# A change to a kernel

A Trainium2 kernel in raw Bass. Each change is traced through the code before it is run; then its result is given, and at the end why.

## The inputs

From the reference program:

~~~python
kernel_name = 'mk_flamingo_gated_d2_seqx_r4_c6ae40'
~~~

The reference program's inputs, by name, type and shape:

~~~text
x: float32 [16, 128, 512]
ctx_512: float32 [16, 128, 128]
g_xattn: float32 [2]
g_ffn: float32 [2]
L0_xattn_Wq: float32 [2048, 512]
L0_xattn_w_kc_q: float32 [16, 128, 384]
L0_xattn_w_kc_kv: float32 [16, 128, 128]
L0_xattn_W_qr: float32 [16, 384, 64]
L0_xattn_W_kr: float32 [16, 128, 64]
L0_xattn_Wo: float32 [512, 2048]
L0_ffn_Wr: float32 [512, 8]
L0_ffn_br: float32 [8]
L0_ffn_W1: float32 [512, 2048]
L0_ffn_b1: float32 [2048]
L0_ffn_W2: float32 [2048, 512]
L0_ffn_b2: float32 [512]
L0_ffn_A1: float32 [8, 16, 512]
L0_ffn_B1: float32 [8, 2048, 16]
L0_ffn_A2: float32 [8, 16, 2048]
L0_ffn_B2: float32 [8, 512, 16]
L1_xattn_Wq: float32 [512, 512]
L1_xattn_Wkv_expand: float32 [1024, 128]
L1_xattn_Wout: float32 [512, 512]
L1_ffn_U: float32 [8, 512, 64]
L1_ffn_V: float32 [8, 64, 512]
L1_ffn_W1: float32 [512, 512]
L1_ffn_b1: float32 [512]
L1_ffn_W2: float32 [512, 8]
L1_ffn_b2: float32 [8]
~~~

## The kernel

This version passes the check below. Parts that the changes do not touch are left out, as marked.

~~~python
from contextlib import ExitStack
import numpy as np
import concourse.bass as bass
from concourse import mybir
ALU = mybir.AluOpType
ACT = mybir.ActivationFunctionType
AX = mybir.AxisListType.X
F32 = mybir.dt.float32
FR = mybir.dt.float32r
BF16 = mybir.dt.bfloat16
U32 = mybir.dt.uint32
NT = 2048
# ... lines 13 to 17 left out
SC3 = float(1.0 / np.sqrt(np.float32(32)))
# ... lines 19 to 21 left out
    def mark(self, key):
        self.n += 1
        assert self.at.setdefault(key, self.n) == self.n, key
        return self.sem, self.by
# ... lines 26 to 34 left out
    def mark(self, key):
        return self.count.mark((self.name, key))
    def __getitem__(self, key):
        return self.count[self.name, key]
class Psum:
    def __init__(self, on_pe, banks):
        self.on_pe, self.banks = on_pe, banks
        self.place, self.before, self.last, self.reader = {}, {}, [None] * 8, {}
    def take(self, key, bank):
        self.place[key], self.before[key], self.last[bank] = bank, self.last[bank], key
        return self.banks[bank]
    def ap(self, key):
        return self.banks[self.place[key]]
# ... lines 48 to 52 left out
    def full(self, key):
        return self.on_pe["full", key]
    def drain(self, key, reader):
        self.reader[key] = reader
        return reader.mark(("read", key))
    def drained(self, key):
        return self.reader[key]["read", key] if key in self.reader else (self.on_pe.sem, 0)
class Ring:
    def __init__(self, banks):
        self.banks, self.n = banks, 0
    def next(self):
        self.n += 1
        return self.banks[(self.n - 1) % len(self.banks)]
class Nothing:
    def then_inc(self, sem, by):
        return self
class Engine:
    def __init__(self, e):
        self.e, self.had = e, {}
    def wait_ge(self, sem, n):
        if self.e is not None and self.had.get(id(sem), 0) < n:
            self.e.wait_ge(sem, n)
            self.had[id(sem)] = n
    def matmul(self, o, w, x, start, stop):
        return self.e.matmul(o, w, x, start=start, stop=stop, skip_group_check=True) if self.e else Nothing()
    def transpose(self, o, x, ident):
        return self.e.transpose(o, x, ident) if self.e else Nothing()
    def act(self, o, x, func, **kw):
        return self.e.activation(o, x, func, **kw) if self.e else Nothing()
    def copy(self, o, x):
        return self.e.tensor_copy(o, x) if self.e else Nothing()
    def tt(self, o, a, b, op):
        return self.e.tensor_tensor(out=o, in0=a, in1=b, op=op) if self.e else Nothing()
    def ts(self, o, a, s1, s2, op0, op1):
        if self.e is None:
            return Nothing()
        if op1 is None:
            return self.e.tensor_scalar(out=o, in0=a, scalar1=s1, scalar2=None, op0=op0)
        return self.e.tensor_scalar(out=o, in0=a, scalar1=s1, scalar2=s2, op0=op0, op1=op1)
# ... lines 92 to 115 left out
def build(nc, i, out):
    ctx = ExitStack()
    with ctx:
# ... lines 119 to 127 left out
        on_pe, on_act, on_dve, on_pool = (sig(n) for n in ("on_pe", "on_act", "on_dve", "on_pool"))
        ps = Psum(on_pe, [ctx.enter_context(nc.psum_tensor(f"bank{k}", [128, 512], F32)) for k in range(8)])
# ... lines 130 to 134 left out
        idb = sb("idb", [128, 128], BF16)
        mkb = sb("mkb", [128, 128], BF16)
# ... lines 137 to 141 left out
        mv = sb("mv", [128, 2, 4, 2], F32)
        ve = sb("ve", [128, 2, 4], F32)
        rstd = sb("rstd", [128, 2, 4], F32)
        st12 = ExitStack()
        MSK = sb("MSK", [128, 2, 512], F32)
# ... lines 147 to 207 left out
        Q3, K3 = MSK[:, 0, :], MSK[:, 1, :]
# ... lines 209 to 241 left out
        d_xf = [sig(f"d_xf{k}", 16) for k in range(4)]
        t_xf = [sig(f"t_xf{k}", 16) for k in range(4)]
        d_x4 = [sig(f"d_x4{k}", 16) for k in range(8)]
        t_x4 = [sig(f"t_x4{k}", 16) for k in range(8)]
# ... lines 246 to 258 stand in the diff
            xr_before[key] = held[-5] if len(held) >= 5 else None
            held.append(key)
        def after1(m):
            return (0, m + 1) if m + 1 < NM else (1, 0)
        def after2(m):
            return (1, m + 1) if m + 1 < NM else (2, 0)
        def after3(m):
            return (2, m + 1) if m + 1 < NM else (3, 0)
        for tb in range(4):
            xr_take("ln", 0, 0, tb)
        for m in range(NM):
            for tb in range(4):
                xr_take("ln", *after1(m), tb)
            for tb in range(4):
                xr_take("fin", 0, m, tb)
        for m in range(NM):
            for tb in range(4):
                xr_take("ln", *after2(m), tb)
# ... lines 277 to 279 left out
        xr_take("ln", 2, 1, 0)
        def ln3_tiles(u):
            m, g = divmod(u, 4)
            of = after3(m) if g < 3 else ((2, m + 2) if m + 2 < NM else (3, 0))
            return [(*of, tb) for tb in ((1, 2), (3,), (), (0,))[g]] if u < 15 else []
        for u in range(16):
            for tile in ln3_tiles(u):
                xr_take("ln", *tile)
            if u % 4 == 2 and u // 4 + 1 < NM:
                xr_take("cx", u // 4 + 1)
# ... lines 290 to 295 stand in the diff
            return d_xr[xr_at[key]][key]
        def xr_free(*key):
            old = xr_before[key]
            if old is None:
                return d_xr[0].sem, 0
            if old[0] == "ln":
# ... lines 302 to 353 left out
        def wo_at(u):
            m, g = divmod(u, 4)
            if g == 3 and m >= 1:
                return [(m - 1, 0)]
            if g == 0 and m >= 2:
                return [(m - 2, 1), (m - 2, 2)]
# ... lines 360 to 372 stand in the diff
                return pe.matmul(o, w[0], x[0], False, stop)
            def ln_turn(ph, m, tb, bank):
                key = "lnT", ph, m, tb
# ... lines 376 to 382 stand in the diff
            def kv_turn(m):
                k = ps.take(("kvT", m), ring4.next())
                pe.wait_ge(*ps.free(("kvT", m)))
                pe.wait_ge(*kvr_ok[m])
# ... lines 387 to 389 left out
            def prep_a(p):
                kq = sKq.rearrange("p (h c k) -> p h c k", h=2, c=3)
                wr = sWr.rearrange("p (h c r) -> p h c r", h=2, c=3)
                k = ps.take(("M", p), ring4.next())
# ... lines 394 to 400 left out
            def prep_b(p):
                wo = sWo.rearrange("p (h n) -> p h n", h=2)
                kc = sKc.rearrange("p (h d) -> p h d", h=2)
                for h in range(2):
                    k = ps.take(("G", p, h), ring4.next())
# ... lines 406 to 410 left out
                k = ps.take(("A", p), ring4.next())
# ... lines 412 to 419 left out
            def q1(u):
                m, p = divmod(u, 8)
                hi, lo = GA[p]
                k = ps.take(("q", u), ring4.next())
# ... lines 424 to 430 left out
            def k1(u):
# ... lines 432 to 434 left out
                k = ps.take(("k", u), ring4.next())
# ... lines 436 to 439 left out
            def scores1(u):
                ks = [ps.take(("s", u, j), ring4.next()) for j in range(2)]
# ... lines 442 to 445 left out
                for b in range(4):
                    s = slice(128 * b, 128 * b + 128)
                    for j in range(2):
                        ins = pe.matmul(ks[j][:, s], Q[64 * j:64 * j + 64, s], K[64 * j:64 * j + 64, s], True, True)
                        if b == 3:
                            ins.then_inc(*ps.fill(("s", u, j)))
            def turn1(u):
                for half in range(2):
                    k = ps.take(("pt", u, half), ring4.next())
# ... lines 455 to 460 left out
            def pv1(u):
# ... lines 462 to 464 left out
                for half in range(2):
                    key = "pv", u, half
                    k = ps.take(key, ring4.next())
# ... lines 468 to 476 left out
            def wo1(u, half):
                m, p = divmod(u, 8)
                for b in (2 * half, 2 * half + 1):
                    if p == 0:
                        ps.take(("acc", m, b), b)
# ... lines 482 to 492 left out
            def router_mm(m, bank):
                k = ps.take(("rl", m), bank)
# ... lines 495 to 501 left out
            def router_t1(m, bank):
                k = ps.take(("t1", m), bank)
# ... lines 504 to 508 left out
            def router_turn(m, bank):
                k = ps.take(("rt", m), bank)
# ... lines 511 to 546 left out
            for u in range(NU + 3):
# ... lines 548 to 573 left out
                if u == 31:
                    router_mm(0, ring4.next())
                    router_t1(0, ring4.next())
                if u == 32:
                    router_turn(0, ring4.next())
                if u == 33:
                    masks_a(0, [ring4.next() for _ in range(3)])
            def stA0(F):
                f = F % 16
                h1, l1 = FB[f][0], FB[f][1]
                k = ps.take(("z1", F), 6 + F % 2)
# ... lines 585 to 597 left out
            def stB(F):
                k = ps.take(("z2", F), ps.place["z1", F])
# ... lines 600 to 603 left out
            def stCu(F):
# ... lines 605 to 607 left out
                if f == 0:
                    ps.take(("u4", m), 4)
                    ps.take(("u5", m), 5)
# ... lines 611 to 618 left out
            def stCm(F, tbs):
# ... lines 620 to 622 left out
                for b in tbs:
                    s = slice(128 * b, 128 * b + 128)
                    if f == 0:
                        ps.take(("acc2", m, b), b)
# ... lines 627 to 630 left out
            def tail_mm(m):
                pe.wait_ge(*ms2_ok[m])
# ... lines 633 to 639 left out
            for F in range(NF):
# ... lines 641 to 652 left out
                elif f == 14:
# ... lines 654 to 656 left out
                    ln_turn(*after2(m), 0, 6 + F % 2)
                    stCu(F - 1)
                    ln_turn(*after2(m), 1, 6 + F % 2)
                    stCm(F - 1, range(4))
                    ln_turn(*after2(m), 2, 6 + F % 2)
                else:
                    stB(F)
                    stCu(F - 1)
                    ln_turn(*after2(m), 3, 6 + (F - 1) % 2)
# ... lines 666 to 684 left out
            def cx_turn(m):
                src = xr_ap("cx", m)
                k = ps.take(("cxT", m), ring3.next())
# ... lines 688 to 693 left out
            def v3(m):
                for b in range(4):
                    s = slice(128 * b, 128 * b + 128)
                    k = ps.take(("v3", m, b), ring3.next())
                    pe.wait_ge(*ps.free(("v3", m, b)))
# ... lines 699 to 708 stand in the diff
                for c in range(4):
# ... lines 710 to 728 stand in the diff
                    s = slice(128 * b, 128 * b + 128)
                    for j in range(4):
# ... lines 731 to 748 stand in the diff
                    pe.wait_ge(*ps.drained(("v3", m, b)))
                for b in range(4):
                    for j in range(4):
                        h = 4 * g + j
                        ins = pe.matmul(k[32 * j:32 * j + 32, 128 * b:128 * b + 128], V3[:, b, 32 * h:32 * h + 32],
                                        PT3[:, 512 * j + 128 * b:512 * j + 128 * b + 128], True, True)
                ins.then_inc(*ps.fill(("av", u)))
            def wo3(m, b):
                s = slice(128 * b, 128 * b + 128)
                OT = OT2[m % 2]
                k = ps.take(("w3", m, b), ring3.next())
                pe.wait_ge(*ps.free(("w3", m, b)))
                for g in range(4):
                    pe.wait_ge(*ps.drained(("av", 4 * m + g)))
                    pe.wait_ge(*p3_ok["O", g])
                    ins = mm3(k[:, :], (OT[:, 0, g, s], OT[:, 1, g, s]), G3[g]["O"], g == 0, g == 3)
                ins.then_inc(*ps.fill(("w3", m, b)))
            def h4(m, ebs, ring):
                for eb in ebs:
                    k = ps.take(("h4", m, eb), ring.next())
                    pe.wait_ge(*ps.free(("h4", m, eb)))
                    pe.wait_ge(*ps.drained(("lnT", 3, m, 3)))
                    pe.wait_ge(*w4_ok["E", eb])
# ... lines 772 to 775 left out
            def logits_a(m):
                k = ps.take(("lt", m), ring8.next())
# ... lines 778 to 784 left out
            def logits_b(m):
                k = ps.take(("lg", m), ring8.next())
                pe.wait_ge(*ps.free(("lg", m)))
                pe.wait_ge(*ps.drained(("lt", m)))
# ... lines 789 to 822 stand in the diff
            for b in range(1, 4):
                wo3(3, b)
            def vx4(m, tb):
                k = ps.take(("vx", m, tb), ring8.next())
                pe.wait_ge(*ps.free(("vx", m, tb)))
                pe.wait_ge(*w4_ok["V", 3])
# ... lines 829 to 832 left out
            def turn4(m, tb):
                k = ps.take(("vt", m, tb), ring8.next())
# ... lines 835 to 839 left out
            def out4(m, tb):
                k = ps.take(("o4", m, tb), ring8.next())
                pe.wait_ge(*ps.free(("o4", m, tb)))
                pe.wait_ge(*ps.drained(("vt", m, tb)))
                pe.wait_ge(*w4_ok["U", 3])
# ... lines 845 to 848 left out
            for m in range(NM):
                more = m + 1 < NM
                if m:
# ... lines 852 to 856 left out
                    if more:
                        ln_turn(3, m + 1, 0, ring8.next())
                for tb in range(5):
# ... lines 860 to 863 left out
                    if more and tb < 4 and (tb >= 1 or m == 0):
                        ln_turn(3, m + 1, tb, ring8.next())
# ... lines 866 to 869 left out
        def scalar(ac):
            def hi_of(key, o, x):
                return ac.act(o, x, ACT.Copy).then_inc(*hi_ok.mark(key))
            def xt_free(ph, m):
# ... lines 874 to 879 left out
                if ph == 2:
                    return (tl_ok["x", 3] if m == 0 else cm_ok[63] if m == 1 else ps.full(("q3", 4 * (m - 2) + 3)))
                return ps.full(("q3", 4 * (m + 2) + 3)) if m < 2 else ps.full(("vx", m - 2, 3))
            def ln_turn(ph, m, tb):
                key = "lnT", ph, m, tb
                v = xv(xt_of(ph, m))[:, 0, :, 128 * tb:128 * tb + 128]
                ac.wait_ge(*ps.full(key))
                if tb == 0:
                    ac.wait_ge(*xt_free(ph, m))
                hi_of(key, v, ps.ap(key)[:, :].rearrange("p (c t) -> p c t", c=4))
# ... lines 890 to 900 left out
            def scores1(u):
                for j in range(2):
# ... lines 903 to 908 left out
                    for b in range(4):
                        c = 512 * j + 128 * b
                        ins = ac.act(Pb[:, c:c + 128], k[:, 128 * b:128 * b + 128], ACT.Exp, bias=S[:, b:b + 1], scale=1.0,
                                     accum_out=S[:, 4 + b:5 + b])
                    ins.then_inc(*ps.drain(("s", u, j), on_act))
            def q1(u):
# ... lines 915 to 917 left out
                ac.act(Q[:, :], ps.ap(("q", u))[:, :], ACT.Copy).then_inc(*ps.drain(("q", u), on_act))
# ... lines 919 to 932 left out
            def w_hi(f):
                for half in range(2):
# ... lines 935 to 940 left out
                    ac.act(FB[f][2 * half], fl_ap[b], ACT.Copy).then_inc(*fh_ok.mark((f, half)))
            def router_mm(m):
# ... lines 943 to 945 left out
                ac.act(rbc[0:8, :], ps.ap(("rl", m))[0:8, :], ACT.Copy).then_inc(*ps.drain(("rl", m), on_act))
            def router_t1(m):
# ... lines 948 to 952 left out
                ac.act(a1b, ps.ap(("t1", m))[:, :], ACT.Copy).then_inc(*ps.drain(("t1", m), on_act))
            def router(m):
                ac.wait_ge(*rx_ok[m])
                ac.act(rt[:, :, :], rt[:, :, :], ACT.Exp).then_inc(*re_ok.mark(m))
# ... lines 957 to 963 left out
            def masks_a(m):
# ... lines 965 to 968 left out
                ac.act(rbc, ps.ap(("mS", m))[:, :], ACT.Copy).then_inc(*ps.drain(("mS", m), on_act))
# ... lines 970 to 973 left out
            def masks_c(m):
                if m:
                    ac.wait_ge(*ms2_ok[m - 1])
                else:
                    ac.wait_ge(*kvr_ok[3])
                ac.act(MSK[:, 0, :], ps.ap(("mA", m))[:, :], ACT.Copy).then_inc(*ps.drain(("mA", m), on_act))
                ac.act(MSK[:, 1, :], ps.ap(("mR", m))[:, :], ACT.Copy).then_inc(*ps.drain(("mR", m), on_act))
            ac.wait_ge(*d_g[0])
            ac.act(tg[:, :], g4[:, :], ACT.Tanh).then_inc(*c_tg.mark(0))
            for tb in range(4):
                ln_turn(0, 0, tb)
            kv_turn(0)
            prep_b(0)
            for u in range(NU + 3):
# ... lines 988 to 998 left out
                if u < NU and 3 <= p <= 6:
                    ln_turn(*after1(m), p - 3)
# ... lines 1001 to 1017 left out
            def gelu1(F):
# ... lines 1019 to 1024 left out
                ac.act(a1b, ps.ap(("z1", F))[:, :], ACT.Gelu_apprx_tanh, bias=b1c[:, f:f + 1],
                       scale=1.0).then_inc(*ps.drain(("z1", F), on_act))
            def gelu2(F):
# ... lines 1028 to 1033 left out
                ac.act(a2b, ps.ap(("z2", F))[:, :], ACT.Gelu_apprx_tanh, bias=b1c[:, f:f + 1],
                       scale=1.0).then_inc(*ps.drain(("z2", F), on_act))
# ... lines 1036 to 1041 left out
            for F in range(NF):
# ... lines 1043 to 1047 left out
                elif f == 14:
                    gelu1(F + 1)
                    for tb in range(3):
                        ln_turn(*after2(m), tb)
                else:
                    ln_turn(*after2(m), 3)
# ... lines 1054 to 1058 left out
                        masks_a(m + 1)
                    tail(m)
                    if more:
                        masks_b(m + 1)
                        gelu1(F + 1)
# ... lines 1064 to 1073 stand in the diff
                if m:
                    ac.wait_ge(*ps.full(("v3", m - 1, 3)))
                hi_of(("cxT", m), CXT[:, 0, :], ps.ap(("cxT", m))[:, :])
            def v3(m, b):
                ac.wait_ge(*ps.full(("v3", m, b)))
                ac.wait_ge(*(ps.full(("av", 4 * m - 1)) if m else ps.full(("acc2", 3, 3))))
                ac.act(V3[:, b, :], ps.ap(("v3", m, b))[:, :], ACT.Copy).then_inc(*ps.drain(("v3", m, b), on_act))
            def exp3(u, js):
                for j in js:
                    S, k = sm3[:, u % 2, j, :], ps.ap(("s3", u, j))
                    ac.wait_ge(*nb_ok["3", u, j])
                    if u >= 2:
                        ac.wait_ge(*ps.full(("pt3", u - 2, j)))
                    for b in range(4):
# ... lines 1088 to 1094 stand in the diff
                    ac.wait_ge(*ps.full(("av", u - 1)))
                ac.act(PT3[:, 512 * b:512 * b + 512], ps.ap(("pt3", u, b))[:, :],
                       ACT.Copy).then_inc(*ps.drain(("pt3", u, b), on_act))
            def av3(u):
                m, g = divmod(u, 4)
                ac.wait_ge(*ps.full(("av", u)))
                if m >= 2:
                    ac.wait_ge(*ps.full(("w3", m - 2, 3)))
                hi_of(("av", u), OT2[m % 2][:, 0, g, :], ps.ap(("av", u))[:, :])
            def h4(m, ebs):
                for eb in ebs:
                    ac.wait_ge(*ps.full(("h4", m, eb)))
                    if m:
                        ac.wait_ge(*ps.full(("lt", m - 1)))
                    else:
                        ac.wait_ge(*ps.full(("pt3", 14, 3)))
# ... lines 1111 to 1117 stand in the diff
            for u in range(18):
                m, g = divmod(u, 4)
# ... lines 1120 to 1131 stand in the diff
                    turn3(u - 2, 2)
                if values:
# ... lines 1134 to 1139 stand in the diff
                    h4(0, (0, 1) if u == 16 else (2, 3))
                if u < 16 and g:
                    for tb in tiles3(u)[g - 1]:
                        ln_turn(*after3(m), tb)
                if u < 16 and g == 3 and m + 1 < NM:
                    cx_turn(m + 1)
                if u >= 2:
                    av3(u - 2)
            def logits(m):
                ac.wait_ge(*ps.full(("lt", m)))
                ac.wait_ge(*(ps.full(("lg", m - 1)) if m else ps.full(("s3", 15, 3))))
                ac.act(LT, ps.ap(("lt", m))[:, :], ACT.Copy).then_inc(*ps.drain(("lt", m), on_act))
# ... lines 1152 to 1157 left out
            for m in range(NM):
# ... lines 1159 to 1162 left out
                if m and more:
                    ln_turn(3, m + 1, 0)
                ac.wait_ge(*al_in[m])
                ac.act(al[:, :, :], al[:, :, :], ACT.Exp).then_inc(*al_ex.mark(m))
                for tb in range(5):
                    if tb >= 1:
                        turn4(m, tb - 1)
                    if more and tb < 4 and (tb >= 1 or m == 0):
                        ln_turn(3, m + 1, tb)
        def vector(ve_):
            e = ve_
            def lo_of(key, o, x, hi):
                e.wait_ge(*hi_ok[key])
                return e.tt(o, x, hi.bitcast(F32), ALU.subtract)
            def ln_pre(ph, m, tb):
                par = (4 * ph + m) % 2
                if ph == 3 and m:
                    x = X4[:, 4 * (m % 2) + tb, :]
                    e.wait_ge(*d_x4[4 * (m % 2) + tb][m])
                else:
                    x = xr_ap("ln", ph, m, tb)
                    e.wait_ge(*xr_ld("ln", ph, m, tb))
                e.bn_stats(st6[:, tb, :], x).then_inc(*on_dve.step())
                e.wait_ge(*on_dve.now())
                e.bn_aggr(mv[:, par, tb, :], st6[:, tb, :]).then_inc(*on_dve.step())
                e.wait_ge(*on_dve.now())
                e.ts(ve[:, par, tb:tb + 1], mv[:, par, tb, 1:2], EPS, None, ALU.add, None).then_inc(*ve_ok.mark((ph, m, tb)))
            def ln_norm(ph, m, tb):
                par = (4 * ph + m) % 2
                o = xr_ap("ln", ph, m, tb)
                x = X4[:, 4 * (m % 2) + tb, :] if ph == 3 and m else o
                e.wait_ge(*rs_ok[ph, m, tb])
                if ph == 3 and m:
                    e.wait_ge(*xr_free("ln", ph, m, tb))
                e.ts(o, x, mv[:, par, tb, 0:1], rstd[:, par, tb:tb + 1], ALU.subtract,
                     ALU.mult).then_inc(*xn_ok.mark((ph, m, tb)))
            def ln_turn(ph, m, tb):
                key = "lnT", ph, m, tb
                v = xv(xt_of(ph, m))[:, :, :, 128 * tb:128 * tb + 128]
                lo_of(key, v[:, 1], ps.ap(key)[:, :].rearrange("p (c t) -> p c t", c=4), v[:, 0]).then_inc(*ps.drain(key, on_dve))
# ... lines 1203 to 1206 left out
            def prep_a(p):
# ... lines 1208 to 1210 left out
                e.copy(Msb[:, :], ps.ap(("M", p))[:, 0:128]).then_inc(*ps.drain(("M", p), on_dve))
# ... lines 1212 to 1217 left out
            def scores1(u):
                for j in range(2):
# ... lines 1220 to 1226 left out
                    e.ts(S[:, 0:4], S[:, 0:4], -1.0, None, ALU.mult, None).then_inc(*nb_ok.mark((u, j)))
# ... lines 1228 to 1231 left out
            def k1(u):
# ... lines 1233 to 1235 left out
                e.copy(K[:, :], ps.ap(("k", u))[:, :]).then_inc(*ps.drain(("k", u), on_dve))
# ... lines 1237 to 1246 left out
            def final1(m, b):
                o = xr_ap("fin", 0, m, b)
                e.wait_ge(*xr_ld("fin", 0, m, b))
                e.wait_ge(*ps.full(("acc", m, b)))
                e.wait_ge(*c_tg[0])
                e.stt(o, ps.banks[b][:, :], tg[:, 0:1], o, ALU.mult, ALU.add).then_inc(*ps.drain(("acc", m, b), on_dve))
            def router_turn(m):
# ... lines 1254 to 1257 left out
                e.tt(rt[:, :, :], ps.ap(("rt", m))[:, 0:32].rearrange("p (t e) -> p t e", t=4),
                     brb[:, :].unsqueeze(1).to_broadcast([128, 4, 8]), ALU.add).then_inc(*ps.drain(("rt", m), on_dve))
            def router(m):
                par = m % 2
# ... lines 1262 to 1269 left out
                e.tt(rt[:, :, :], rt[:, :, :], bc(S(0), 8), ALU.subtract).then_inc(*rx_ok.mark(m))
                e.wait_ge(*re_ok[m])
# ... lines 1272 to 1303 left out
                e.tt(mB, mB, mA, ALU.subtract).then_inc(*ms_ok.mark(m))
# ... lines 1305 to 1307 left out
            def masks_a(m):
# ... lines 1309 to 1312 left out
                e.tt(a2b, ps.ap(("mA", m))[:, :], a1b, ALU.mult).then_inc(*xA_ok.mark(m))
# ... lines 1314 to 1316 left out
                e.tt(a2b, ps.ap(("mB", m))[:, :], a1b, ALU.mult).then_inc(*ps.drain(("mB", m), on_dve))
# ... lines 1318 to 1328 left out
            for u in range(NU + 3):
                m, p = divmod(u, 8)
                if u < NU and 3 <= p <= 6:
                    ln_norm(*after1(m), p - 3)
# ... lines 1333 to 1347 left out
                if u < NU and 3 <= p <= 6:
                    ln_turn(*after1(m), p - 3)
                if u < NU and 2 <= p <= 5:
                    ln_pre(*after1(m), p - 2)
# ... lines 1352 to 1365 left out
            def split1(F):
# ... lines 1367 to 1376 left out
                e.copy(H[0], a1b).then_inc(*on_dve.step())
                e.wait_ge(*on_dve.now())
                e.tt(H[1], a1b, H[0].bitcast(F32), ALU.subtract).then_inc(*on_dve.step())
            def split2(F):
                H = AHf[F % 2]
                e.wait_ge(*ps.drained(("z2", F)))
                e.copy(H[2], a2b).then_inc(*on_dve.step())
                e.wait_ge(*on_dve.now())
                e.tt(H[3], a2b, H[2].bitcast(F32), ALU.subtract).then_inc(*s2_ok.mark(F))
            def mix(F):
# ... lines 1387 to 1389 left out
                e.tt(a2b, a2b, rbc, ALU.mult).then_inc(*on_dve.step())
# ... lines 1391 to 1393 left out
                e.copy(H[4], a2b).then_inc(*on_dve.step())
                e.wait_ge(*on_dve.now())
                e.tt(H[5], a2b, H[4].bitcast(F32), ALU.subtract).then_inc(*s3_ok.mark(F))
            def tail_x(m):
                for tb in range(4):
                    o = xr_ap("tail", 1, m, tb)
                    e.wait_ge(*xr_ld("tail", 1, m, tb))
                    e.stt(o, b2b, w12c[:, m % 2, tb:tb + 1], o, ALU.mult, ALU.add).then_inc(*tl_ok2.mark((m, tb)))
            def tail_a(m):
                e.wait_ge(*ps.full(("u4", m)))
                e.wait_ge(*ps.drained(("mA", m)))
                e.tt(MSK[:, 0, :], MSK[:, 0, :], ps.banks[4][:, :], ALU.mult).then_inc(*ps.drain(("u4", m), on_dve))
                e.wait_ge(*ps.full(("u5", m)))
                e.wait_ge(*ps.drained(("mR", m)))
                e.tt(MSK[:, 1, :], MSK[:, 1, :], ps.banks[5][:, :], ALU.mult).then_inc(*ps.drain(("u5", m), on_dve))
            def tail_b(m):
# ... lines 1410 to 1412 left out
                lo_of(("tail", m), AHf[1][1], MSK[:, 0, :], AHf[1][0]).then_inc(*ms2_ok.mark(m))
            def tail_out(m):
                for tb in range(4):
                    o = xr_ap("tail", 1, m, tb)
                    e.wait_ge(*tl_ok2[m, tb])
                    e.wait_ge(*ps.full(("acc2", m, tb)))
                    e.stt(o, ps.banks[tb][:, :], w1c[:, m % 2, tb:tb + 1], o, ALU.mult,
                          ALU.add).then_inc(*ps.drain(("acc2", m, tb), on_dve))
            for F in range(NF):
                m, f = divmod(F, 16)
                more = m + 1 < NM
                if 10 <= f <= 13:
                    ln_pre(*after2(m), f - 10)
                if 11 <= f <= 14:
                    ln_norm(*after2(m), f - 11)
                split1(F)
                split2(F)
                if f == 15:
                    ln_turn(*after2(m), 3)
# ... lines 1432 to 1434 left out
                if f == 14:
                    for tb in range(3):
                        ln_turn(*after2(m), tb)
# ... lines 1438 to 1451 left out
            def v3(m):
                for b in (0, 2):
                    e.wait_ge(*ps.full(("v3", m, b)))
                    e.wait_ge(*(ps.full(("av", 4 * m - 1)) if m else ps.full(("acc2", 3, 3))))
                    e.copy(V3[:, b, :], ps.ap(("v3", m, b))[:, :]).then_inc(*ps.drain(("v3", m, b), on_dve))
            def k3(u):
# ... lines 1458 to 1463 stand in the diff
                    e.wait_ge(*nm3_ok[u - 2, j])
                e.minus_max(sm3[:, u % 2, j, 0:4], ps.ap(("s3", u, j))[:, :].rearrange("p (h l) -> p h l", h=4)).then_inc(
# ... lines 1466 to 1472 stand in the diff
                if u:
                    e.wait_ge(*ps.full(("av", u - 1)))
                e.copy(PT3[:, 512 * b:512 * b + 512], ps.ap(("pt3", u, b))[:, :]).then_inc(*ps.drain(("pt3", u, b), on_dve))
            def av3(u):
                m, g = divmod(u, 4)
                OT = OT2[m % 2]
                lo_of(("av", u), OT[:, 1, g, :], ps.ap(("av", u))[:, :], OT[:, 0, g, :]).then_inc(*ps.drain(("av", u), on_dve))
            def final3(m, b):
                e.wait_ge(*d_xf[b][m])
                e.wait_ge(*ps.full(("w3", m, b)))
                e.stt(XF[:, b, :], ps.ap(("w3", m, b))[:, :], tg[:, 2:3], XF[:, b, :], ALU.mult,
                      ALU.add).then_inc(*ps.drain(("w3", m, b), on_dve))
            cx_turn(0)
            k3(0)
            tail_out(NM - 1)
            v3(0)
            for u in range(18):
                m, g = divmod(u, 4)
# ... lines 1491 to 1503 stand in the diff
                    final3(*block)
                if u >= 2:
                    turn3(u - 2, 0)
                    turn3(u - 2, 1)
                if 1 <= u <= 16:
                    inverse(u - 1, 2)
                if 1 < u < 16:
                    k3(u)
                if 1 < u < 16 and g < 3:
                    for tb in tiles3(u)[g]:
                        ln_pre(*after3(m), tb)
                if u < 16 and g:
                    for tb in tiles3(u)[g - 1]:
                        ln_turn(*after3(m), tb)
                if u < 16 and g == 3 and m + 1 < NM:
# ... lines 1519 to 1532 stand in the diff
                    return on_dve.now()
                e.wait_ge(*ps.full(("lg", m)))
                e.wait_ge(*d_c4[3])
                e.tt(al[:, :, :], ps.ap(("lg", m))[:, 0:32].rearrange("p (t k) -> p t k", t=4),
                     b24[:, :].unsqueeze(1).to_broadcast([128, 4, 8]), ALU.add).then_inc(*ps.drain(("lg", m), on_dve))
# ... lines 1538 to 1540 left out
                e.tt(al[:, :, :], al[:, :, :], bc(s4[:, 0, :], 8), ALU.subtract).then_inc(*al_in.mark(m))
                e.wait_ge(*al_ex[m])
# ... lines 1543 to 1546 left out
                a = chain(e.tt(al[:, :, :], al[:, :, :], bc(s4[:, 1, :], 8), ALU.mult))
                return a
            def vx4(m, tb, a):
# ... lines 1550 to 1553 left out
                e.wait_ge(*(ps.full(("vt", (t - 2) // 4, (t - 2) % 4)) if t >= 2 else ps.full(("pt3", 15, 3))))
                e.tt(VX[:, tb % 2, :].rearrange("p (k r) -> p k r", k=8), ps.ap(key)[:, :].rearrange("p (k r) -> p k r", k=8),
                     bc(al[:, tb, :], 64), ALU.mult).then_inc(*ps.drain(key, on_dve))
# ... lines 1557 to 1559 left out
            def out4(m, tb):
# ... lines 1561 to 1563 left out
                e.stt(X4[:, n, :], ps.ap(("o4", m, tb))[:, :], tg[:, 3:4], X4[:, n, :], ALU.mult,
# ... lines 1565 to 1569 left out
            for m in range(NM):
                more = m + 1 < NM
                if more and m:
                    ln_pre(3, m + 1, 0)
                    ln_pre(3, m + 1, 1)
                    ln_norm(3, m + 1, 0)
                    ln_norm(3, m + 1, 1)
                if m:
# ... lines 1578 to 1580 left out
                    if more:
                        ln_turn(3, m + 1, 0)
                if m == 0:
                    ln_pre(3, 1, 0)
                    ln_pre(3, 1, 1)
                for tb in range(5):
                    if more and tb < 4 and (tb >= 2 or m == 0):
                        ln_norm(3, m + 1, tb)
# ... lines 1589 to 1592 left out
                    if more and tb < 4 and (tb >= 1 or m == 0):
                        ln_turn(3, m + 1, tb)
                    if more and tb < 2:
                        ln_pre(3, m + 1, tb + 2)
# ... lines 1597 to 1600 left out
        def gpsimd(e):
            def rstd_of(ph, m, tb):
                par = (4 * ph + m) % 2
                e.wait_ge(*ve_ok[ph, m, tb])
                e.wait_ge(*c_mh[0])
                e.tt(rstd[:, par, tb:tb + 1], ve[:, par, tb:tb + 1], mhalf[:, 0:1], ALU.pow).then_inc(*rs_ok.mark((ph, m, tb)))
            def split(hi, lo, x):
                e.copy(hi, x).then_inc(*on_pool.step())
                e.wait_ge(*on_pool.now())
                return e.tt(lo, x, hi.bitcast(F32), ALU.subtract)
            def kv_rope(m):
                cb = cs[:, 0, :].unsqueeze(1).to_broadcast([128, 4, 128])
                sl = cs[:, 1, 0:64].unsqueeze(1).to_broadcast([128, 4, 64])
                sr = cs[:, 1, 64:128].unsqueeze(1).to_broadcast([128, 4, 64])
# ... lines 1615 to 1619 left out
                e.tt(kvr[:, :, :], kvc[:, :, :], cb, ALU.mult).then_inc(*on_pool.step())
                if m:
                    e.wait_ge(*kvr_ok[m - 1])
                e.tt(tB[:, :, 0:64], kvc[:, :, 64:128], sl, ALU.mult).then_inc(*on_pool.step())
                e.tt(tB[:, :, 64:128], kvc[:, :, 0:64], sr, ALU.mult).then_inc(*kvc_rd.mark(m))
                e.wait_ge(*on_pool.now())
# ... lines 1626 to 1632 left out
            def norm1(u):
                for j in range(2):
                    v = Pb[:, 512 * j:512 * j + 512].rearrange("p (h l) -> p h l", h=4)
                    e.wait_ge(*rc_ok[u, j])
                    e.tt(v, v, bc(sm[:, j, 4:8], 128), ALU.mult).then_inc(*nm_ok.mark((u, j)))
            def router_weights():
                e.wait_ge(*d_sel[0])
                e.copy(SEL[0:24, :, :].rearrange("p a n -> p (a n)"), slots[2][0:24, :]).then_inc(*c_sel.mark(0))
# ... lines 1641 to 1646 left out
            def w_split(f, by_act):
                for half in range(2):
                    b = fl_buf[f, half]
                    hi, lo = FB[f][2 * half], FB[f][2 * half + 1]
                    if by_act:
                        e.wait_ge(*fh_ok[f, half])
                        e.tt(lo, fl_ap[b], hi.bitcast(F32), ALU.subtract).then_inc(*f_ok.mark((f, half)))
# ... lines 1654 to 1692 left out
            for F in range(NF):
# ... lines 1694 to 1696 left out
                for n in pc_step.get(F, ()):
# ... lines 1698 to 1700 left out
                    split(*dst, slots[n % 2][:, 0:w]).then_inc(*p3_ok.mark((kind, g)))
# ... lines 1702 to 1707 left out
            for n in pc_rest:
                kind, g, _, w, dst, last = pieces[n]
                e.wait_ge(*d_slot[n % 2]["p3", n])
                e.wait_ge(*cm_ok[48 + last])
                split(*dst, slots[n % 2][:, 0:w]).then_inc(*p3_ok.mark((kind, g)))
            def norm3(u, j):
# ... lines 1714 to 1719 stand in the diff
                if kind == "U":
                    e.wait_ge(*ps.full(("w3", 2, 3)))
                split(hi, lo, slots[n % 6]).then_inc(*w4_ok.mark((kind, c)))
            for u in range(18):
                m, g = divmod(u, 4)
                if 1 <= u <= 16:
                    for j in range(4):
                        norm3(u - 1, j)
# ... lines 1728 to 1736 stand in the diff
            for n in range(8, 12):
                w4_split(n)
            for m in range(NM - 1):
                for tb in range(4):
                    rstd_of(3, m + 1, tb)
        def sync(e):
            def ln_load(ph, m, tb):
                e.wait_ge(*xr_free("ln", ph, m, tb))
                if ph:
                    e.wait_ge(*stored(ph, m, tb))
                e.dma(xr_ap("ln", ph, m, tb), rows(ph, m, tb)).then_inc(*d_xr[xr_at["ln", ph, m, tb]].mark(("ln", ph, m, tb)))
            def x_load(kind, ph, m, tb):
# ... lines 1749 to 1752 left out
                e.dma(xr_ap(*key), rows(ph, m, tb)).then_inc(*d_xr[xr_at[key]].mark(key))
            def x_store(kind, ph, m, tb, acc):
                key = kind, ph, m, tb
                e.wait_ge(*ps.drained(acc))
                e.dma(rows(ph + 1, m, tb), xr_ap(*key)).then_inc(*t_xr[xr_at[key]].mark(key))
# ... lines 1758 to 1795 left out
            e.dma(idb[:, :], i["identb"]).then_inc(*d_id.mark(1))
            e.dma(mkb[:, :], i["maskb"]).then_inc(*d_id.mark(2))
# ... lines 1798 to 1841 left out
            for F in range(NF):
# ... lines 1843 to 1845 left out
                for n in pc_step.get(F, ()):
                    e.wait_ge(*(p3_ok[pieces[n - 2][0:2]] if n >= 2 else f_ok[f_last[n]]))
# ... lines 1848 to 1860 left out
            for n in pc_rest:
                e.wait_ge(*p3_ok[pieces[n - 2][0:2]])
# ... lines 1863 to 1867 left out
            def x4_load(m):
                for tb in range(4):
                    n = 4 * (m % 2) + tb
                    e.wait_ge(*(t_x4[n][m - 2] if m >= 2 else ps.full(("av", 15))))
# ... lines 1872 to 1891 left out
            for u in range(18):
# ... lines 1893 to 1897 left out
                for n in w4_step.get(u, ()):
                    if n >= 6:
                        e.wait_ge(*w4_ok[w4[n - 6][0:2]])
                    elif n < 2:
                        e.wait_ge(*p3_ok[pieces[12 if n == 0 else 11][0:2]])
# ... lines 1903 to 1948 left out
        ps.last = [None] * 8
# ... lines 1950 to 2033 left out
~~~

## The check

Each version is built for the chip and then run in the instruction-level simulator with its race detector on. The run must end, and the outputs must be finite and agree with the reference within bounds. A version can fail by a data race, a semaphore race, a deadlock, NaN or inf, wrong values, a read of memory that it has not written, or a refusal by the build. The simulator fills memory that was never written with NaN and refuses most reads of bytes that still belong to an earlier tile.

## Change 1, to the kernel above

~~~diff
--- before.py
+++ after.py
@@ -246,13 +246,13 @@
         def kinds(count, names):
             return [Part(count, n) for n in names.split()]
         wo_ok, cu_ok, cm_ok, tl_ok = kinds(on_pe, "wo_ok cu_ok cm_ok tl_ok")
-        c_tg, hi_ok, fh_ok, re_ok, al_ex = kinds(on_act, "c_tg hi_ok fh_ok re_ok al_ex")
+        c_tg, hi_ok, fh_ok, re_ok, al_ex, ex_ok = kinds(on_act, "c_tg hi_ok fh_ok re_ok al_ex ex_ok")
         ve_ok, xn_ok, nb_ok, rc_ok, rx_ok, ms_ok = kinds(on_dve, "ve_ok xn_ok nb_ok rc_ok rx_ok ms_ok")
         xA_ok, TA_ok, TB_ok, s2_ok, s3_ok, t_ok = kinds(on_dve, "xA_ok TA_ok TB_ok s2_ok s3_ok t_ok")
         ms2_ok, tl_ok2, tl_sum, al_in = kinds(on_dve, "ms2_ok tl_ok2 tl_sum al_in")
         c_mh, c_sel, rs_ok, kvc_rd, kvr_ok, kvl_ok = kinds(on_pool, "c_mh c_sel rs_ok kvc_rd kvr_ok kvl_ok")
         wkr_ok, nm_ok, f_ok, wab_ok, ba_ok = kinds(on_pool, "wkr_ok nm_ok f_ok wab_ok ba_ok")
-        p3_ok, w4_ok, nm3_ok = kinds(on_pool, "p3_ok w4_ok nm3_ok")
+        p3_ok, w4_ok, nm3_ok, xp_ok = kinds(on_pool, "p3_ok w4_ok nm3_ok xp_ok")
         xr_at, xr_before, held = {}, {}, []
         def xr_take(*key):
             xr_at[key] = len(held) % 5
@@ -290,6 +290,7 @@
         for m in range(1, NM):
             for tb in range(4):
                 xr_take("ln", 3, m, tb)
+        normed_by_pool = ((2, 1), (2, 2), (2, 3), (3, 0))
         def xr_ap(*key):
             return XR[:, xr_at[key], :]
         def xr_ld(*key):
@@ -360,13 +361,24 @@
             if g == 1 and m >= 2:
                 return [(m - 2, 3)]
             return []
+        def banks3(u):
+            return (4, 5, 6, 7) if u == 1 else (0, 1, 2, 3)
+        def seeded(u):
+            return 7 <= u < 16 and u % 4 != 2
+        def by_vector(u):
+            return (0,) if u % 4 == 1 else (0, 1)
+        mask3 = mkb[:, :].unsqueeze(1).to_broadcast([128, 4, 128])
+        def blocks3(k):
+            return k[:, :].rearrange("p (b l) -> p b l", b=4)
+        def exps_over(u, j):
+            return ex_ok["3", u, j] if seeded(u + 1) else ps.drained(("s3", u, j))
         def h3(t, c):
             return t[:, 512 * c:512 * c + 512]
         def tiles3(u):
             return ((0,), (1, 2), (3,)) if u >= 4 else ((), (0, 1, 2), (3,))
         def tensor(pe):
             ring4, ring8 = Ring((4, 5, 6, 7)), Ring((6, 7, 4, 5, 0, 1, 2, 3))
-            ring3 = Ring((6, 7, 4, 5))
+            ring3, ring2 = Ring((6, 7, 4, 5)), Ring((0, 1, 2, 3, 0, 1, 4, 5, 2, 6))
             def mm3(o, w, x, start, stop):
                 pe.matmul(o, w[1], x[0], start, False)
                 pe.matmul(o, w[0], x[1], False, False)
@@ -376,7 +388,7 @@
                 k = ps.take(key, bank)
                 src = xr_ap("ln", ph, m, tb)
                 pe.wait_ge(*ps.free(key))
-                pe.wait_ge(*xn_ok[ph, m, tb])
+                pe.wait_ge(*(xp_ok if (ph, m) in normed_by_pool else xn_ok)[ph, m, tb])
                 for c in range(4):
                     ins = pe.transpose(k[:, 128 * c:128 * c + 128], src[:, 128 * c:128 * c + 128], ident[:, :])
                 ins.then_inc(*ps.fill(key))
@@ -699,10 +711,10 @@
                     pe.wait_ge(*ps.drained(("cxT", m)))
                     pe.wait_ge(*p3_ok["V", 0])
                     mm3(k[:, :], (CXT[:, 0, s], CXT[:, 1, s]), WV, True, True).then_inc(*ps.fill(("v3", m, b)))
-            def q3(u):
+            def q3(u, ring):
                 m, g = divmod(u, 4)
                 hi, lo = G3[g]["Q"]
-                k = ps.take(("q3", u), ring3.next())
+                k = ps.take(("q3", u), ring.next())
                 pe.wait_ge(*ps.free(("q3", u)))
                 pe.wait_ge(*ps.drained(("lnT", 2, m, 3)))
                 pe.wait_ge(*p3_ok["K", g])
@@ -710,19 +722,19 @@
                     s = slice(128 * c, 128 * c + 128)
                     ins = mm3(k[:, :], (hi[:, s], lo[:, s]), xh(xt_of(2, m), c), c == 0, c == 3)
                 ins.then_inc(*ps.fill(("q3", u)))
-            def k3(u):
+            def k3(u, ring):
                 m, g = divmod(u, 4)
-                k = ps.take(("k3", u), ring3.next())
+                k = ps.take(("k3", u), ring.next())
                 pe.wait_ge(*ps.free(("k3", u)))
                 pe.wait_ge(*ps.drained(("cxT", m)))
                 pe.wait_ge(*p3_ok["K", g])
                 mm3(k[:, :], G3[g]["K"], (CXT[:, 0, :], CXT[:, 1, :]), True, True).then_inc(*ps.fill(("k3", u)))
             def scores3(u):
-                ks = [ps.take(("s3", u, j), j) for j in range(4)]
+                ks = [ps.take(("s3", u, j), banks3(u)[j]) for j in range(4)]
                 for j in range(4):
                     pe.wait_ge(*ps.free(("s3", u, j)))
-                    pe.matmul(ks[j][:, :].rearrange("p (b l) -> p b l", b=4), idb[:, :],
-                              mkb[:, :].unsqueeze(1).to_broadcast([128, 4, 128]), True, False)
+                    if not seeded(u):
+                        pe.matmul(blocks3(ks[j]), idb[:, :], mask3, True, False)
                 pe.wait_ge(*ps.drained(("q3", u)))
                 pe.wait_ge(*ps.drained(("k3", u)))
                 for b in range(4):
@@ -731,18 +743,18 @@
                         ins = pe.matmul(ks[j][:, s], Q3[32 * j:32 * j + 32, s], K3[32 * j:32 * j + 32, s], False, True)
                         if b == 3:
                             ins.then_inc(*ps.fill(("s3", u, j)))
-            def turn3(u):
+            def turn3(u, ring):
                 for b in range(4):
-                    k = ps.take(("pt3", u, b), ring3.next())
+                    k = ps.take(("pt3", u, b), ring.next())
                     pe.wait_ge(*ps.free(("pt3", u, b)))
                     pe.wait_ge(*nm3_ok[u, b])
                     for n in range(4):
                         s = slice(512 * b + 128 * n, 512 * b + 128 * n + 128)
                         ins = pe.transpose(k[:, 128 * n:128 * n + 128], P3[:, u % 2, s], ident[:, :])
                     ins.then_inc(*ps.fill(("pt3", u, b)))
-            def av3(u):
+            def av3(u, ring):
                 m, g = divmod(u, 4)
-                k = ps.take(("av", u), ring3.next())
+                k = ps.take(("av", u), ring.next())
                 pe.wait_ge(*ps.free(("av", u)))
                 for b in range(4):
                     pe.wait_ge(*ps.drained(("pt3", u, b)))
@@ -789,34 +801,35 @@
                 for tb in range(4):
                     ins = pe.matmul(k[:, 8 * tb:8 * tb + 8], LT[:, 128 * tb:128 * tb + 128], sel4[:, :], True, True)
                 ins.then_inc(*ps.fill(("lg", m)))
-            q3(0)
+            q3(0, ring3)
             cx_turn(0)
             tail_mm(NM - 1)
-            k3(0)
+            k3(0, ring3)
             v3(0)
             for u in range(18):
                 m, g = divmod(u, 4)
+                ring = ring2 if u == 2 else ring3
                 if 1 <= u <= 16:
                     scores3(u - 1)
                 if 1 <= u < 16:
-                    q3(u)
+                    q3(u, ring)
                 if u > 4 and g == 2:
                     v3(m)
                 for block in wo_at(u):
                     wo3(*block)
                 if u >= 2:
-                    turn3(u - 2)
+                    turn3(u - 2, ring)
                 if 0 < u < 16:
-                    k3(u)
+                    k3(u, ring)
                 if u >= 16:
                     h4(0, (0, 1) if u == 16 else (2, 3), ring3)
                 if u < 16 and g:
                     for tb in tiles3(u)[g - 1]:
-                        ln_turn(*after3(m), tb, ring3.next())
+                        ln_turn(*after3(m), tb, ring.next())
                 if u < 16 and g == 3 and m + 1 < NM:
                     cx_turn(m + 1)
                 if u >= 2:
-                    av3(u - 2)
+                    av3(u - 2, ring)
             logits_a(0)
             wo3(3, 0)
             logits_b(0)
@@ -1064,10 +1077,10 @@
                         masks_c(m + 1)
                 if 1 <= F < 8:
                     w_hi(F + 8)
-            def q3_out(u):
-                ac.wait_ge(*ps.full(("q3", u)))
-                ac.wait_ge(*(ps.full(("s3", u - 1, 3)) if u else ms2_ok[3]))
-                ac.act(Q3[:, :], ps.ap(("q3", u))[:, :], ACT.Copy, scale=SC3).then_inc(*ps.drain(("q3", u), on_act))
+            def q3_first():
+                ac.wait_ge(*ps.full(("q3", 0)))
+                ac.wait_ge(*ms2_ok[3])
+                ac.act(Q3[:, :], ps.ap(("q3", 0))[:, :], ACT.Copy, scale=SC3).then_inc(*ps.drain(("q3", 0), on_act))
             def cx_turn(m):
                 ac.wait_ge(*ps.full(("cxT", m)))
                 ac.wait_ge(*(ps.full(("k3", 4 * m - 1)) if m else cm_ok[63]))
@@ -1088,7 +1101,10 @@
                         c = 512 * j + 128 * b
                         ins = ac.act(P3[:, u % 2, c:c + 128], k[:, 128 * b:128 * b + 128], ACT.Exp, bias=S[:, b:b + 1],
                                      scale=1.0, accum_out=S[:, 4 + b:5 + b])
-                    ins.then_inc(*ps.drain(("s3", u, j), on_act))
+                    ins.then_inc(*(ex_ok.mark(("3", u, j)) if seeded(u + 1) else ps.drain(("s3", u, j), on_act)))
+            def seed3(u, j):
+                ac.wait_ge(*ex_ok["3", u - 1, j])
+                ac.act(blocks3(ps.ap(("s3", u - 1, j))), mask3, ACT.Copy).then_inc(*ps.drain(("s3", u - 1, j), on_act))
             def turn3(u, b):
                 ac.wait_ge(*ps.full(("pt3", u, b)))
                 if u:
@@ -1111,7 +1127,7 @@
                         ac.wait_ge(*d_c4[3])
                     ac.act(H4[:, eb, :], ps.ap(("h4", m, eb))[:, :], ACT.Relu, bias=b14[:, eb:eb + 1],
                            scale=1.0).then_inc(*ps.drain(("h4", m, eb), on_act))
-            q3_out(0)
+            q3_first()
             cx_turn(0)
             v3(0, 1)
             v3(0, 3)
@@ -1120,12 +1136,13 @@
                 project, values = bool(wo_at(u)), u > 4 and g == 2
                 if 1 <= u <= 16:
                     exp3(u - 1, (0, 1))
-                if 1 <= u < 16:
-                    q3_out(u)
                 if values:
                     v3(m, 1)
                 if 1 <= u <= 16:
                     exp3(u - 1, (2, 3) if project else (2,))
+                if seeded(u):
+                    for j in range(len(by_vector(u)), 3):
+                        seed3(u, j)
                 if values:
                     v3(m, 3)
                 if u >= 2:
@@ -1134,6 +1151,8 @@
                     exp3(u - 1, (3,))
                 if u >= 2:
                     turn3(u - 2, 3)
+                if seeded(u):
+                    seed3(u, 3)
                 if 1 <= u <= 16 and not project and not values:
                     exp3(u - 1, (3,))
                 if u >= 16:
@@ -1458,6 +1477,13 @@
                 e.wait_ge(*ps.full(("k3", u)))
                 e.wait_ge(*(ps.full(("s3", u - 1, 3)) if u else ms2_ok[3]))
                 e.copy(K3[:, :], ps.ap(("k3", u))[:, :]).then_inc(*ps.drain(("k3", u), on_dve))
+            def q3_out(u):
+                e.wait_ge(*ps.full(("q3", u)))
+                e.wait_ge(*ps.full(("s3", u - 1, 3)))
+                e.ts(Q3[:, :], ps.ap(("q3", u))[:, :], SC3, None, ALU.mult, None).then_inc(*ps.drain(("q3", u), on_dve))
+            def seed3(u, j):
+                e.wait_ge(*ex_ok["3", u - 1, j])
+                e.copy(blocks3(ps.ap(("s3", u - 1, j))), mask3).then_inc(*ps.drain(("s3", u - 1, j), on_dve))
             def largest(u, j):
                 e.wait_ge(*ps.full(("s3", u, j)))
                 if u >= 2:
@@ -1466,7 +1492,7 @@
                     *nb_ok.mark(("3", u, j)))
             def inverse(u, j):
                 S = sm3[:, u % 2, j, :]
-                e.wait_ge(*ps.drained(("s3", u, j)))
+                e.wait_ge(*exps_over(u, j))
                 e.recip(S[:, 4:8], S[:, 4:8]).then_inc(*rc_ok.mark(("3", u, j)))
             def turn3(u, b):
                 e.wait_ge(*ps.full(("pt3", u, b)))
@@ -1491,13 +1517,18 @@
                 if 1 <= u <= 16:
                     for j in range(4):
                         largest(u - 1, j)
-                    if u == 1:
-                        k3(1)
+                if 1 <= u < 16:
+                    q3_out(u)
+                if u == 1:
+                    k3(1)
+                if u >= 3:
+                    av3(u - 3)
+                if 1 <= u <= 16:
                     inverse(u - 1, 0)
                     inverse(u - 1, 1)
-                if u == 2:
-                    for tb in range(3):
-                        ln_norm(2, 1, tb)
+                if seeded(u):
+                    for j in by_vector(u):
+                        seed3(u, j)
                 if u > 4 and g == 2:
                     v3(m)
                 for block in wo_at(u):
@@ -1519,14 +1550,10 @@
                     cx_turn(m + 1)
                 if 1 <= u <= 16:
                     inverse(u - 1, 3)
-                if u >= 2:
-                    av3(u - 2)
-                if u < 16 and g < 3:
+                if u == 1:
                     for tb in tiles3(u)[g]:
-                        if u == 1:
-                            ln_pre(2, 1, tb)
-                        else:
-                            ln_norm(*after3(m), tb)
+                        ln_pre(2, 1, tb)
+            av3(15)
             def logits(m):
                 def chain(ins):
                     ins.then_inc(*on_dve.step())
@@ -1714,6 +1741,12 @@
                 v = P3[:, u % 2, 512 * j:512 * j + 512].rearrange("p (h l) -> p h l", h=4)
                 e.wait_ge(*rc_ok["3", u, j])
                 e.tt(v, v, bc(sm3[:, u % 2, j, 4:8], 128), ALU.mult).then_inc(*nm3_ok.mark((u, j)))
+            def ln_norm(ph, m, tb):
+                par = (4 * ph + m) % 2
+                o = xr_ap("ln", ph, m, tb)
+                e.wait_ge(*rs_ok[ph, m, tb])
+                e.ts(o, o, mv[:, par, tb, 0:1], rstd[:, par, tb:tb + 1], ALU.subtract,
+                     ALU.mult).then_inc(*xp_ok.mark((ph, m, tb)))
             def w4_split(n):
                 kind, c, hi, lo, _ = w4[n]
                 e.wait_ge(*d_slot[n % 6]["w4", n])
@@ -1728,9 +1761,13 @@
                 if 1 < u < 16 and g < 3:
                     for tb in tiles3(u)[g]:
                         rstd_of(*after3(m), tb)
+                    for tb in tiles3(u)[g]:
+                        ln_norm(*after3(m), tb)
                 if u == 1:
                     for tb in tiles3(u)[g]:
                         rstd_of(2, 1, tb)
+                    for tb in tiles3(u)[g]:
+                        ln_norm(2, 1, tb)
                 for n in w4_step.get(u, ()):
                     if w4[n][0] != "U":
                         w4_split(n)
~~~

### Trace

1. The hunks, in order.
 - New counters `ex_ok` (ACT) and `xp_ok` (Pool).
 - `normed_by_pool` names phases (2,1), (2,2), (2,3), (3,0).
 - Helpers: `banks3`, `seeded`, `by_vector`, `mask3`, `exps_over`; also `ring2`.
 - PE `ln_turn` waits on `xp_ok` for those phases.
 - `q3`, `k3`, `turn3`, `av3` take a ring; `scores3(1)` uses banks 4-7, and seeded units skip the mask matmul.
 - ACT: `q3_out` shrinks to `q3_first`; `exp3` marks `ex_ok` before a seed; `seed3` writes `mask3` into the bank.
 - DVE: gains `q3_out` and `seed3`; `inverse` waits on `exps_over`; `av3` moves one turn later, with `av3(15)` after the loop; `ln_norm` of the `normed_by_pool` tiles goes away.
 - Pool: gains `ln_norm`, after `rstd_of`.

2. Which units are seeded? `7 <= u < 16 and u % 4 != 2` gives 7, 8, 9, 11, 12, 13, 15. In turn u, `seed3(u, j)` writes the bank of `("s3", u-1, j)`, and `scores3(u)` runs in turn u+1. Vector takes j=0,1 (only 0 at 9 and 13), ACT takes `range(len(by_vector(u)), 3)` and then 3. Each of the four banks is seeded exactly once.

3. Could `seed3(u,3)` on ACT stand before its own `exp3(u-1,(3,))`? It waits on `ex_ok["3", u-1, 3]`, and the last printed `exp3(u-1, (3,))` follows it, under `not project and not values`. `wo_at` is non-empty at 7, 11, 15 (g=3, m>=1), at 8, 12, 16 and at 9, 13, 17. All seven seeded turns therefore have `project` true, and `exp3(u-1, (2, 3) if project else (2,))` issues j=3 earlier. No self-wait arises.

4. Do the exp marks match their waiters? `exp3(u-1)` tests `seeded(u)` and marks `ex_ok`; `exps_over(u-1, j)` tests the same. For u-1=15, `seeded(16)` is false, so the drain mark stays on the exp. `drained(("s3",6,0))` becomes the DVE seed mark, `drained(("s3",6,2))` the ACT one. In `scores3(7)`, `ps.free` guards bank j against the previous holder `("s3",6,j)`. The body of `free` is left out, but the same call guarded the exp reads. DVE writes bank 0 only after `ex_ok` for that bank, so it does not meet ACT's exp there.

5. Does a scores matmul with start False add onto the engine-written seed? The Trainium skill's PSUM page says VectorE and ScalarE writes change no written bits, and a matmul without `first_mm` adds where the bit is set. `scores3(6)` issues `pe.matmul(blocks3(ks[j]), idb, mask3, True, False)` over 128 x 512, which sets every bit in banks 0-3. From turn 6 on only `s3` takes banks 0-3 (`ring3` holds 6,7,4,5). For u=8 the bits left by 7 remain, and so on through 9; 10 starts afresh with the mask matmul, and 11 follows. Stop has no effect on bits by that page. The seed is non-zero, which the page calls unsafe only where a bit may be clear. Here every bit is set, so the sum is mask plus scores.

6. Are the seed operands legal and loaded? The output is fp32 PSUM viewed [128,4,128]; the input is bf16 `mkb` with a zero step on the middle dimension, the same element count. `mkb` is loaded by the sync queue, and PE used it for `scores3(0)` long before; ACT and DVE wait on PE completions after that, so the load is ordered before their reads.

7. The `ring2` turn, by hand. Takes of `ring3` before turn 2: q3(0)=6, cxT=7, k3(0)=4, v3=5,6,7,4, q3(1)=5, k3(1)=6. `scores3(1)` takes 4 (v3 b3), 5 (q3(1)), 6 (k3(1)), 7 (v3 b2). The two projections are drained by DVE in turn 1, and the scores need them anyway. Turn 2: q3(2)=0, pt=1,2,3,0, k3(2)=1, three LN turns=4,5,2, av(0)=6, ten entries in all. pt b3 in bank 0 waits for DVE `q3_out(2)`, which needs only q3(2) and s3(1,3), both issued earlier. k3(2) in bank 1 waits for DVE `turn3(0,0)`, which precedes DVE `k3(2)`. LN in 4 and 5 waits for exps of s3(1,0..1), and av in 6 for s3(1,2); ACT issues these first. No cycle.

8. Turn 3: `ring3` resumes at bank 7: q3(3)=7 (s3(1,3)), pt=4,5,6,7, where 6 follows av(0). DVE's `av3(0)` now stands in turn 3 before `inverse` and `turn3`, so it frees 6. `scores3(2)` needs banks 0-3 from pt3(0,3), k3(2), the third LN turn, and pt3(0,2), all drained in turn 2.

9. Does the delayed `av3` block a middle or last turn? Turn 6: q3, v3 b0..b3; v3 b2 takes av(3)'s bank. DVE issues `av3(3)` right after `q3_out(6)`, whose projection precedes the values on PE. Turn 7: pt b1 takes av(4)'s bank, and DVE `av3(4)` precedes its seeds. `wo3(0,0)` at 7 needs av(0..3), available. At 17, `av3(14)` leads, and `av3(15)` after the loop waits for ACT's high half, which ends ACT's turn 17. PE's `wo3(3,0)` follows that.

10. Does `q3_out` on DVE overwrite Q3 early? It waits for `full(("s3", u-1, 3))`, the last of the scores matmuls in PE order, and for q3. The skill's TensorE page says matmuls complete in program order. The scale `SC3` goes in as an immediate with one op. `xt_free` depends on `full(q3)`, which moves nowhere. `k3(1)` follows `q3_out(1)`, as PE issues them.

11. The normalisation on Pool. All operands are SBUF fp32. It waits for `rs_ok` on Pool's own counter, which covers the skill's warning about consecutive Pool instructions. `rs_ok` comes after `ve_ok`, which follows a completed `bn_aggr`, so `mv` is written. Trips: turn 1 norms (2,1) tiles 0-2, PE turns them in 2; turn 2 norms tile 3, turned in 3; turn 4 norms (2,2) tile 0, turned in 5; turn 14 norms (3,0) tile 3, turned in 15. Every `xp_ok` wait has its mark.

12. Could a later `ln_pre` overwrite `mv` under Pool? Parity repeats two m later. Between them DVE's `ln_turn` waits for PE's transposes, which waited for `xp_ok`. That orders `mv`, `ve` and `rstd`. DVE's `ln_pre(2,1,·)` at the end of turn 1 follows `inverse(0,3)`, so Pool's four `norm3(0,j)` can finish first. Users of `xn_ok` in omitted lines cannot be judged.

13. Weighing: no printed line gives a missing mark, a cycle or an unguarded bank. The riskiest new access is the start-False scores matmul on a seeded bank; it is closed by the full-width start-True mask matmul of units 6, 10 and 14 and by banks 0-3 staying private afterwards. The expectation is that the version passes, with the residual risk in `free` and other omitted lines.

Verdict before the run: it passes the check (chance of passing: 84 in 100).

### Result

The version passed the check. It also gave the right result on a Trainium2 chip.

## Why change 1 passed

A near version deadlocked:

~~~text
DeadlockException: Deadlock detected!
simulate(): machine quiescent with 75 timeline(s) still parked — deadlock:
  core 0 I-10808: parked on SemWait { wait: SyncWait { sync_type: semaphore, id: 100, ant_name: Some("on_pe"), wait_mode: sem_ge_imm, wait_value: Some(744), wait_reg: None }, receive_overhead_ns: 7 }
  core 0 I-13026: parked on SemWait { wait: SyncWait { sync_type: semaphore, id: 100, ant_name: Some("on_pe"), wait_mode: sem_ge_imm, wait_value: Some(747), wait_reg: None }, receive_overhead_ns: 8 }
[cut]
~~~

From that version to this one:

~~~diff
--- before.py
+++ after.py
@@ -379,5 +379,5 @@
         def tensor(pe):
             ring4, ring8 = Ring((4, 5, 6, 7)), Ring((6, 7, 4, 5, 0, 1, 2, 3))
-            ring3, ring2 = Ring((6, 7, 4, 5)), Ring((0, 1, 2, 3, 0, 1, 4, 5, 6, 7))
+            ring3, ring2 = Ring((6, 7, 4, 5)), Ring((0, 1, 2, 3, 0, 1, 4, 5, 2, 6))
             def mm3(o, w, x, start, stop):
                 pe.matmul(o, w[1], x[0], start, False)
~~~

The tight place is the restart of `ring3` in turn 3. Its first nine takes are 6, 7, 4, 5, 6, 7, 4, 5, 6, so `q3(3)` takes bank 7. On the Vector queue, `q3_out(3)` now stands ahead of `av3(0)`, since `av3(u - 3)` comes after `q3_out(u)`.

In the near version the tenth `ring2` entry put `av(0)` in bank 7 as well. PE's `q3(3)` then waits in `ps.free` for the drain of `("av", 0)`. That drain is Vector's `av3(0)`, queued behind `q3_out(3)`, which waits for `full(("q3", 3))`: a cycle. The message shows a quiescent machine and parked waits on `on_pe` for 744 and 747. It names no keys, so tying one of them to `("q3", 3)` is likely, not proven.

The passing line ends in `2, 6`. The third LN turn takes bank 2 and `av(0)` bank 6. The previous holder of bank 7 is then `("s3", 1, 3)`, whose exps do not need `q3_out(3)`. Bank 6 is next taken by `("pt3", 1, 2)`, after `q3(3)` on PE, so Vector can pass `q3_out(3)` and drain `av(0)`. In other loop turns `av` and the next `q3` are neighbours in `ring3` and never share a bank. The rule is from the code: each engine runs its stream in order and blocks at a wait.

The trace in hindsight. The forecast was right. Step 8 decided it: it recounts correctly to `q3(3)=7 (s3(1,3))` and finds bank 6 reused only by the transposes. It does not say that bank 7 for `av(0)` would close a cycle through `q3_out(3)`, and step 13 names another access as the riskiest.

Step 5 is false in "From turn 6 on only `s3` takes banks 0-3": after the loop `ring8`, `(6, 7, 4, 5, 0, 1, 2, 3)`, takes them too. The claim holds inside the loop, which is all its argument needs.

Steps 4 and 13 rest on the left-out body of `free`, and step 12 leaves omitted `xn_ok` users open. The pass, in the simulator and on a chip, settles these doubts for this version.

To carry over. When a bank ring is swapped for one turn and a drain is moved later on its engine, check the first take after the ring resumes: its bank's previous drain must not stand behind the instruction that waits for that take.
